# A change to a kernel

A Trainium2 kernel in raw Bass. Each change is traced through the code before it is run; then its result is given, and at the end why.

## The inputs

From the reference program:

~~~python
kernel_name = 'mk_macaron_d1_jaxref_r8_eb19ef'
_drawn_inputs = setup_inputs
def setup_inputs(seed: int=0):
    np.random.seed(seed)
    _w = jnp.asarray
    def _L0_attn_setup():
        import jax, jax.numpy as jnp
        import numpy as np
        B, T, C, H = (4, 256, 128, 16)
        D = C // H
        SCALE = float(np.sqrt(C / H))
        key = jax.random.key(seed)
        ks = jax.random.split(key, 6)
        s = 0.02
        return {'X': jax.random.normal(ks[0], (B, T, C), dtype=jnp.float32), 'Wq': jax.random.normal(ks[1], (C, C), dtype=jnp.float32) * s, 'Wk': jax.random.normal(ks[2], (C, C), dtype=jnp.float32) * s, 'Wv': jax.random.normal(ks[3], (C, C), dtype=jnp.float32) * s, 'Wo': jax.random.normal(ks[4], (C, C), dtype=jnp.float32) * s, 'bo': jax.random.normal(ks[5], (C,), dtype=jnp.float32) * s}
    _L0_attn_in = _L0_attn_setup()
    def _L0_ffn_setup():
        import jax, jax.numpy as jnp
        import numpy as np
        BLOCK = 16
        _GRID = jnp.array([0.0, 0.5, 1.0, 1.5, 2.0, 3.0, 4.0, 6.0], dtype=jnp.float32)
        _MID = jnp.array([0.25, 0.75, 1.25, 1.75, 2.5, 3.5, 5.0], dtype=jnp.float32)
        def fp4_quant_dequant(x):
            shape = x.shape
            xb = x.reshape(shape[:-1] + (shape[-1] // BLOCK, BLOCK))
            scale = jnp.max(jnp.abs(xb), axis=-1, keepdims=True) / 6.0
            scale = jnp.maximum(scale, jnp.float32(1e-12))
            xn = xb / scale
            idx = jnp.searchsorted(_MID, jnp.abs(xn))
            q = _GRID[idx] * jnp.sign(xn) * scale
            return q.reshape(shape)
        def fp4_linear(x, w):
            xq = fp4_quant_dequant(x)
            wq = fp4_quant_dequant(w)
            return jnp.einsum('bsk,nk->bsn', xq, wq)
        key = jax.random.key(seed)
        k1, k2, k3, k4 = jax.random.split(key, 4)
        H, I = (128, 352)
        x = jax.random.normal(k1, (4, 512, H), dtype=jnp.float32)
        w_gate = jax.random.normal(k2, (I, H), dtype=jnp.float32) * 0.02
        w_up = jax.random.normal(k3, (I, H), dtype=jnp.float32) * 0.02
        w_down = jax.random.normal(k4, (H, I), dtype=jnp.float32) * 0.02
        return {'x': x, 'w_gate': w_gate, 'w_up': w_up, 'w_down': w_down}
    _L0_ffn_in = _L0_ffn_setup()
    _d = {'L0_attn_X': _L0_attn_in['X'], 'L0_attn_Wq': _L0_attn_in['Wq'], 'L0_attn_Wk': _L0_attn_in['Wk'], 'L0_attn_Wv': _L0_attn_in['Wv'], 'L0_attn_Wo': _L0_attn_in['Wo'], 'L0_attn_bo': _L0_attn_in['bo'], 'L0_ffn_w_gate': _L0_ffn_in['w_gate'], 'L0_ffn_w_up': _L0_ffn_in['w_up'], 'L0_ffn_w_down': _L0_ffn_in['w_down']}
    _x0 = _d['L0_attn_X']
    _d['L0_attn_X'] = jax.random.normal(jax.random.fold_in(jax.random.key(seed), 1), (16, 256, 128), dtype=_x0.dtype)
    del _x0
    return _d
def setup_inputs(seed=0):
    import zlib
    import numpy as np
    out = dict(_drawn_inputs(seed))
    spreads = {}
    factors = {'L0_attn_Wq': 8.0,
     'L0_attn_Wk': 8.0,
     'L0_attn_Wv': 7.223,
     'L0_attn_Wo': 7.073,
     'L0_ffn_w_gate': 5.66,
     'L0_ffn_w_up': 5.501,
     'L0_ffn_w_down': 5.522}
    for name, (base, spread) in spreads.items():
        noise = np.random.default_rng([zlib.crc32(name.encode()), seed]).standard_normal(out[name].shape)
        drawn = base * np.exp(spread * noise) if base else spread * noise
        out[name] = jnp.asarray(drawn.astype(out[name].dtype))
    for name, factor in factors.items():
        out[name] = (out[name] * factor).astype(out[name].dtype)
    return out
~~~

## The kernel

This version passes the check below. Parts that the changes do not touch are left out, as marked.

~~~python
from contextlib import ExitStack
import numpy as np
import concourse.bass as bass
from concourse import mybir
F32 = mybir.dt.float32
BF16 = mybir.dt.bfloat16
I16 = mybir.dt.int16
ALU = mybir.AluOpType
ACT = mybir.ActivationFunctionType
AX_X = mybir.AxisListType.X
P = 128
T = 256
NT = T // P
H = 16
D = 8
BLOCK = 16
HG = 4
GROUPS = H // HG
CHUNKS = 3 * GROUPS
PARTS = 3
QROWS = PARTS * PARTS * D
SROWS = QROWS + PARTS
VW = 32
EPS = 1e-5
NEG = -1.0e30
SCALE_MIN = 1e-12
BELOW_ONE = float(np.float32(1.0) - np.float32(2.0) ** -24)
EXP_BITS = 0x4080
MAGIC_MUL, MAGIC_ADD = 48.0, 80.0
QSTEPS = 8
QEXPS = 6
FFN_LAG = {step: lag for lag, steps in enumerate((
# ... lines 33 to 37 left out
)) for step in steps.split()}
FFN_ORDER = "xT lnS hq lnA lnE xq gu0 xr hr h0 hT0 gu1 lnN hT1 dn h1".split()
FFN_UNROLL = 2
ATT_LAG = {step: lag for lag, steps in enumerate((
    "lnS lnA lnE",
    "lnN xT bias stack qk split",
    "v S0 S1 S2 S3 S4 S5 S6 S7",
    "S8 S9 S10 S11 nmS nm ST0",
    "ST1 ST2 ST3 ST4 ST5 AV0 ST6 ST7 AV1 ST8 ST9 ST10 ST11 AV2",
    "AV3 oT0 oT1 yT",
    "wo",
)) for step in steps.split()}
ATT_ORDER = """
ST1 ST2 S8 lnN AV3 S9 v S10 ST3 xT wo S11 nmS ST4 ST5 AV0 ST6 oT0 ST7 bias nm stack S0 qk AV1
split S1 S2 ST8 ST9 lnS S3 oT1 ST10 lnA S4 lnE ST11 S5 yT ST0 S6 AV2 S7
""".split()
ATT_UNROLL = 3
FFN_TO_ATT = [0, 0, 1, 0, 1, 0, 1, 0, 1, 1, 1, 1]
ATT_TO_FFN = [0, 0, 0, 1, 0, 1, 0, 1, 0, 1, 1]
assert sorted(FFN_ORDER) == sorted(FFN_LAG) and sorted(ATT_ORDER) == sorted(ATT_LAG)
ATT_BANK = {"xT": "at0", "qk": "at0", "v": "at1", "nm": "at1", "oT0": "at0", "oT1": "at1", "yT": "at1", "wo": "at1"}
ATT_BANK.update({f"S{c}": f"s{c % 2}" for c in range(CHUNKS)})
ATT_BANK.update({f"ST{c}": f"st{c % 2}" for c in range(CHUNKS)})
ATT_BANK.update({f"AV{g}": f"ot{g % 2}" for g in range(GROUPS)})
SERIES = {k: (k, 0, 1) for k in ("xT", "qk", "v", "nm", "yT", "wo")}
# ... lines 63 to 66 left out
def count(step, b):
    name, n, length = SERIES[step]
    return name, length * b + n + 1
# ... lines 70 to 82 left out
def first(b, n):
    return isinstance(b, int) and b < n
def wait_apart(eng, semaphore, n, passed):
    eng.wait_ge(semaphore, n)
    if not isinstance(n, int):
        eng.sem_inc(passed, 1)
class Pipeline:
    def __init__(self, order, lag, unroll, batches, steps):
        self.order, self.lag, self.unroll, self.batches, self.steps = order, lag, unroll, batches, steps
        depth = max(lag.values())
        self.start = depth + 1
        self.end = self.start + (batches - self.start) // unroll * unroll
        self.stop = batches + depth
    def iteration(self, it, turn):
        for name in self.order:
            b = it - self.lag[name]
            if name in self.steps and not (isinstance(it, int) and not 0 <= b < self.batches):
                self.steps[name](b, (turn - self.lag[name]) % self.unroll, it)
    def peeled(self, its):
        for it in its:
            self.iteration(it, it)
    def loop(self, eng):
        with eng.Fori(self.start, self.end - self.unroll + 1, self.unroll) as i:
            for u in range(self.unroll):
                self.iteration(i + u, self.start + u)
def all_phases(eng, ffn1, att, ffn2, done=0):
    ffn1.peeled(range(done, ffn1.start))
    ffn1.loop(eng)
    hand_over(ffn1, att, FFN_TO_ATT)
    att.loop(eng)
    hand_over(att, ffn2, ATT_TO_FFN)
    ffn2.loop(eng)
    ffn2.peeled(range(ffn2.end, ffn2.stop))
def hand_over(a, b, mix):
    at = [a.end, 0]
    for n in mix:
        (a, b)[n].peeled([at[n]])
        at[n] += 1
    assert at == [a.stop, b.start]
def macaron_kernel(nc, X, Wq, Wk, Wv, Wo, bo, Wg, Wu, Wd, out):
    NB, _, C = X.shape
    I = Wg.shape[0]
    KT = -(-I // P)
    KLAST = I - (KT - 1) * P
    SCALE = 1.0 / float(np.sqrt(C / H))
    LNSTEPS = 2 * NT + 1
    N_STORED = 3
    N_LOADED = 2
    assert C == P == H * D and X.shape[1] == T
    x_dram = X.rearrange("b (j p) c -> p b j c", p=P)
    out_dram = out.rearrange("b (j p) c -> p b j c", p=P)
    ctx = ExitStack()
    with ctx:
        def sb(name, shape, dt=F32):
            return ctx.enter_context(nc.sbuf_tensor(name, shape, dt))
        def sem(name):
            return ctx.enter_context(nc.semaphore(name))
        x_all = sb("x_all", [P, NB, NT, C])
        ident = sb("ident", [P, P])
        ident_bf = sb("ident_bf", [P, P], BF16)
        zeros_bf = sb("zeros_bf", [P, HG, P], BF16)
# ... lines 144 to 147 left out
        bias2 = sb("bias2", [P, NT, C])
        wqkvo = sb("wqkvo", [P, 4, C])
        wqk = sb("wqk", [P, 2, D, H])
        wguT = sb("wguT", [P, 2, I])
        wdT = sb("wdT", [P, KT, C])
        class QuantBuffers:
            def __init__(self, n, m, turns):
                self.m, self.blocks = m, m // BLOCK
                self.amax, self.inv = (sb(f"{n}_{k}", [P, m // BLOCK]) for k in ("amax", "inv"))
                self.scale = sb(f"{n}_scale", [P, turns, m // BLOCK])
                self.normed = sb(f"{n}_normed", [P, m])
                self.odd, self.exps, self.magic, self.sum = (
                    sb(f"{n}_{k}", [P, m], BF16) for k in ("odd", "exps", "magic", "sum"))
                self.grid = sb(f"{n}_grid", [P, turns, m], BF16)
                self.out = sb(f"{n}_out", [P, turns, m])
                self.step = sem(f"{n}_step")
                self.magic_ready = sem(f"{n}_magic_ready")
                self.ready = sem(f"{n}_ready")
        class NormBuffers:
            def __init__(self, n, turns):
                self.stats, self.mv = sb(f"{n}_stats", [P, NT, 6]), sb(f"{n}_mv", [P, NT, 2])
                self.var_eps, self.rstd = sb(f"{n}_var_eps", [P, NT]), sb(f"{n}_rstd", [P, NT])
                self.mean_neg = sb(f"{n}_mean_neg", [P, NT])
                self.out = sb(f"{n}_out", [P, turns, NT * C])
                self.shift = sb(f"{n}_shift", [P, NT])
                self.step = sem(f"{n}_step")
                self.rstd_ready = sem(f"{n}_rstd_ready")
                self.mean_neg_ready = sem(f"{n}_mean_neg_ready")
                self.shift_ready = sem(f"{n}_shift_ready")
                self.out_ready = sem(f"{n}_out_ready")
        wn = 3 * KT * P
        w_raw = sb("w_raw", [P, wn])
        wquant = QuantBuffers("w", wn, 1)
        fln = NormBuffers("fln", 2)
        xquant = QuantBuffers("xq", NT * C, 2)
        hquant = QuantBuffers("hq", NT * I, 2)
        f_xT = sb("f_xT", [P, 2, T])
        f_silu = sb("f_silu", [P, NT, I])
        f_h = sb("f_h", [P, NT, I])
        f_hT = sb("f_hT", [P, KT, T])
        aln = NormBuffers("aln", 1)
        a_xT = sb("a_xT", [P, T])
        qk_rest = sb("qk_rest", [P, 2 * T])
        qk_parts = sb("qk_parts", [P, ATT_UNROLL, PARTS, 2 * T], BF16)
        q_stack = sb("q_stack", [P, ATT_UNROLL, H, T], BF16)
        k_stack = sb("k_stack", [P, ATT_UNROLL, H, T], BF16)
        v_stack = sb("v_stack", [P, ATT_UNROLL, NT, H, VW])
        nm = sb("nm", [P, NT, H])
        nm_rest = sb("nm_rest", [P, NT, H])
        nm_parts = sb("nm_parts", [P, NT, PARTS, H], BF16)
        nmT = sb("nmT", [PARTS * H, ATT_UNROLL, T], BF16)
        probs = sb("probs", [P, CHUNKS, 512])
        oT = sb("oT", [P, ATT_UNROLL, GROUPS, T])
        row_inv = sb("row_inv", [P, NT, H])
        y = sb("y", [P, NT, C])
        yT = sb("yT", [P, T])
        q_dram = nc.dram_tensor("q_parts", (ATT_UNROLL, PARTS, D, H, T), BF16, kind="Internal").ap()
        k_dram = nc.dram_tensor("k_parts", (ATT_UNROLL, 2 * PARTS - 1, D, H, T), BF16, kind="Internal").ap()
        banks = [ctx.enter_context(nc.psum_tensor(f"bank{i}", [P, 512], F32)) for i in range(8)]
        s0, s1, st0, st1, ot0, ot1, at0, at1 = banks
        att_ps = {"s0": s0, "s1": s1, "st0": st0, "st1": st1, "ot0": ot0, "ot1": ot1, "at0": at0, "at1": at1}
        class FfnBanks:
            def __init__(self, gate, up, xT, hT, dn):
                self.gate, self.up, self.xT, self.hT, self.dn = gate, up, xT, hT, dn
        ffn1_ps = FfnBanks(gate=(at0, s0), up=(at1, s1), xT=st0, hT=(ot0, ot1), dn=st1)
        ffn2_ps = FfnBanks(gate=(s0, st0), up=(s1, st1), xT=ot0, hT=(ot1, at0), dn=at1)
        X_CHUNKS = [(0, 2), (2, NB)]
        x_loaded = [sem(f"x_loaded{i}") for i in range(len(X_CHUNKS))]
        w_cleared, w_loaded, wa_loaded, bias_loaded = sem("w_cleared"), sem("w_loaded"), sem("wa_loaded"), sem("bias_loaded")
        wqk_ready, consts, ones_ready, ones_stacked = sem("wqk_ready"), sem("consts"), sem("ones_ready"), sem("ones_stacked")
        wT_filled, wT_read = sem("wT_filled"), sem("wT_read")
        f_xT_filled, f_xT_read = sem("f_xT_filled"), sem("f_xT_read")
# ... lines 220 to 226 left out
        filled = {k: sem(f"{k}_filled") for k in series}
        taken = {k: sem(f"{k}_taken") for k in series}
        parts1_ready, parts2_ready, parts3_ready = (
            sem("parts1_ready"), sem("parts2_ready"), sem("parts3_ready"))
        parts_stored, stacks_loaded, bias_added = sem("parts_stored"), sem("stacks_loaded"), sem("bias_added")
# ... lines 232 to 234 left out
        CONSTS = 10
        block = ctx.enter_context(nc.Block())
        @block.sync
        def _(sp):
            def load_x(n):
                lo, hi = X_CHUNKS[n]
                sp.dma_start(x_all[:, lo:hi], x_dram[:, lo:hi]).then_inc(x_loaded[n], 16)
# ... lines 242 to 253 left out
            sp.dma_start(k_stack[QROWS:SROWS, :, :, :].rearrange("p s h t -> p (s h) t"),
                         ones[:, :].unsqueeze(1).to_broadcast([PARTS, ATT_UNROLL * H, T])).then_inc(ones_stacked, 16)
            def stack(b, s, it):
                wait_apart(sp, parts3_ready, b + 1, passed_sp)
                if not first(b, 1):
                    wait_apart(sp, stacks_loaded, 16 * N_LOADED * b, passed_sp)
                for parts, first_part, n, lo in ((q_dram, 0, PARTS, 0), (k_dram, 0, PARTS, T), (k_dram, PARTS, PARTS - 1, T)):
                    sp.dma_start(parts[s, first_part:first_part + n].rearrange("i d h t -> (d h) i t"),
                                 qk_parts[:, s, 0:n, lo:lo + T]).then_inc(parts_stored, 16)
                wait_apart(sp, parts_stored, 16 * N_STORED * (b + 1), passed_sp)
                if not first(b, ATT_UNROLL):
                    wait_apart(sp, filled["ST"], CHUNKS * (b - ATT_UNROLL + 1), passed_sp)
                part = D * H * T
                for stack, parts, apart in ((q_stack, q_dram[s], 0), (k_stack, k_dram[s], part)):
                    turns = bass.AP(parts.tensor, parts.offset, [[H * T, PARTS * D], [apart, PARTS], [1, H * T]])
                    sp.dma_start(stack[0:QROWS, s], turns).then_inc(stacks_loaded, 16)
            def load_nm(b, s, it):
                wait_apart(sp, taken["nm"], b + 1, passed_sp)
                if not first(b, ATT_UNROLL):
                    wait_apart(sp, filled["ST"], CHUNKS * (b - ATT_UNROLL + 1), passed_sp)
                sp.dma_start(q_stack[QROWS:SROWS, s, :, :], nmT[:, s, :]).then_inc(nm_loaded, 16)
            att = Pipeline(ATT_ORDER, ATT_LAG, ATT_UNROLL, NB, {"stack": stack, "nm": load_nm})
# ... lines 276 to 283 left out
        def _(pool):
# ... lines 285 to 306 left out
            def rescale(q, n, s):
                pool.wait_ge(q.step, QSTEPS * (n + 1))
                nc.gpsimd.tensor_tensor(
                    q.out[:, s, :].rearrange("p (n k) -> p n k", k=BLOCK), q.grid[:, s, :].rearrange("p (n k) -> p n k", k=BLOCK),
                    q.scale[:, s, :].unsqueeze(2).to_broadcast([P, q.blocks, BLOCK]), ALU.mult).then_inc(q.ready, 1)
            def ffn(base, ps):
                def x_rescale(b, s, it):
                    if base or not first(b, 2):
                        pool.wait_ge(f_xT_filled, b + base - 1)
                    rescale(xquant, b + base, s)
                def h_rescale(b, s, it):
                    if base or not first(b, 2):
                        pool.wait_ge(hT_filled[NT - 1], b + base - 1)
                    rescale(hquant, b + base, s)
                steps = {"lnE": lambda b, s, it: inverse_std(fln, b + base), "xr": x_rescale, "hr": h_rescale}
                return Pipeline(FFN_ORDER, FFN_LAG, FFN_UNROLL, NB, steps)
            def third_parts(b, s, it):
                pool.wait_ge(parts2_ready, b + 1)
                nc.gpsimd.tensor_tensor(qk_parts[:, s, 2, :], qk_rest[:, :], qk_parts[:, s, 1, :],
                                        ALU.subtract).then_inc(parts3_ready, 1)
            def bias(b, s, it):
                pool.wait_ge(aln.out_ready, NT * (b + 1))
                nc.gpsimd.tensor_tensor(x_all[:, b, :, :], x_all[:, b, :, :], bias2[:, :, :], ALU.add).then_inc(bias_added, 1)
            def mask(c):
                r = c % 3
                heads, stride = (2, T) if r < 2 else (HG, P)
                def f(b, s, it):
                    wait_apart(pool, taken["ST"], CHUNKS * b + c + 1, passed_pool)
                    v = probs[:, c, :].rearrange("p (h q) -> p h q", q=stride)[:, :, 0:P]
                    nc.gpsimd.affine_select(out=v, in_=v, compare_op=ALU.is_ge, fill=0.0, base=0,
                                            pattern=[[0, heads], [1, P]], channel_multiplier=-1).then_inc(masked, 1)
                return f
# ... lines 339 to 351 left out
        def _(act):
            def norm_apply(ln, turn, n, b, out_used):
                act.wait_ge(ln.shift_ready, n + 1)
                if out_used:
                    act.wait_ge(*out_used)
                for j in range(NT):
                    nc.scalar.activation(ln.out[:, turn, C * j:C * j + C], x_all[:, b, j, :], ACT.Identity,
                                         scale=ln.rstd[:, j:j + 1], bias=ln.shift[:, j:j + 1]).then_inc(ln.out_ready, 1)
            def magic(q, n):
                act.wait_ge(q.step, QSTEPS * n + QEXPS)
                nc.scalar.activation(q.magic[:, :], q.exps[:, :], ACT.Copy, scale=MAGIC_MUL, bias=MAGIC_ADD).then_inc(q.magic_ready, 1)
            def ffn(base, ps):
                def magic_weights(b, s, it):
                    if not base and first(b, 1):
                        magic(wquant, 0)
                def x_norm(b, s, it):
                    norm_apply(fln, s, b + base, b, (xquant.step, QSTEPS * (b + base - 1)) if base or not first(b, 2) else None)
                def down(b, s, it):
                    act.wait_ge(dn_filled, b + base + 1)
                    nc.scalar.copy(x_all[:, b, :, :].rearrange("p j c -> p (j c)"), ps.dn[:, 0:NT * C]).then_inc(x_ready, 1)
                def x_copy(b, s, it):
                    act.wait_ge(f_xT_filled, b + base + 1)
                    if base or not first(b, 2):
                        act.wait_ge(gu_filled[NT - 1], b + base - 1)
                    nc.scalar.copy(f_xT[:, s, :], ps.xT[:, 0:T]).then_inc(f_xT_read, 1)
                def gate_silu(j):
                    def f(b, s, it):
                        act.wait_ge(gu_filled[j], b + base + 1)
                        if base or not first(b, 1):
                            act.wait_ge(h_ready[j], b + base)
                        nc.scalar.activation(f_silu[:, j, :], ps.gate[j][:, 0:I], ACT.Silu).then_inc(silu_ready[j], 1)
                    return f
                def h_copy(j):
                    def f(b, s, it):
                        act.wait_ge(hT_filled[j], b + base + 1)
                        if base or not first(b, 1):
                            act.wait_ge(dn_filled, b + base)
                        cols = slice(P * j, P * j + P)
                        nc.scalar.copy(f_hT[:, 0:KT - 1, cols],
                                       ps.hT[j][:, 0:(KT - 1) * P].rearrange("p (t c) -> p t c", c=P)).then_inc(hT_read[j], 1)
                        nc.scalar.copy(f_hT[0:KLAST, KT - 1, cols], ps.hT[j][0:KLAST, (KT - 1) * P:KT * P]).then_inc(hT_read[j], 1)
                    return f
# ... lines 394 to 398 left out
            def wait_filled(step, b):
                k, n = count(step, b)
                act.wait_ge(filled[k], n)
                return att_ps[ATT_BANK[step]], taken[k]
            def a_norm(b, s, it):
                norm_apply(aln, 0, b, b, (filled["xT"], b) if not first(b, 1) else None)
            def a_x_copy(b, s, it):
                ps, done = wait_filled("xT", b)
                if not first(b, 1):
                    act.wait_ge(filled["v"], b)
                nc.scalar.copy(a_xT[:, :], ps[:, 0:T]).then_inc(done, 1)
            def first_parts(b, s, it):
                ps, _ = wait_filled("qk", b)
                if not first(b, ATT_UNROLL):
                    act.wait_ge(parts_stored, 16 * N_STORED * (b - ATT_UNROLL + 1))
                nc.scalar.copy(qk_parts[:, s, 0, :], ps[:, :]).then_inc(parts1_ready, 1)
            def second_parts(b, s, it):
                act.wait_ge(taken["qk"], b + 1)
                nc.scalar.copy(qk_parts[:, s, 1, :], qk_rest[:, :]).then_inc(parts2_ready, 1)
            def v_copy(b, s, it):
                ps, done = wait_filled("v", b)
                if first(b, 1):
                    act.wait_ge(consts, CONSTS)
                if not first(b, ATT_UNROLL):
                    act.wait_ge(filled["AV"], GROUPS * (b - ATT_UNROLL + 1))
                nc.scalar.copy(v_stack[:, s, :, :, 0:D],
                               ps[:, 0:T].rearrange("p (j h d) -> p j h d", j=NT, d=D)).then_inc(done, 1)
            def nm_copy(b, s, it):
                ps, done = wait_filled("nm", b)
                if not first(b, ATT_UNROLL):
                    act.wait_ge(nm_loaded, 16 * (b - ATT_UNROLL + 1))
                nc.scalar.copy(nmT[:, s, :], ps[0:PARTS * H, 0:P].bitcast(BF16)).then_inc(done, 1)
            def exp(c):
                g = c // 3
                def f(b, s, it):
                    ps, done = wait_filled(f"ST{c}", b)
                    if not first(b, 1):
                        act.wait_ge(filled["AV"], GROUPS * (b - 1) + g + 1)
                    nc.scalar.activation(probs[:, c, :], ps[:, :], ACT.Exp, scale=SCALE).then_inc(done, 1)
                return f
            def o_copy(g):
                def f(b, s, it):
                    ps, done = wait_filled(f"AV{g}", b)
                    if not first(b, 2):
                        act.wait_ge(filled["oT"], NT * (b - 1))
                    nc.scalar.copy(oT[:, s, g, :], ps[:, 0:T]).then_inc(done, 1)
                return f
            def y_copy(b, s, it):
                ps, done = wait_filled("yT", b)
                if not first(b, 1):
                    act.wait_ge(filled["wo"], b)
                nc.scalar.copy(yT[:, :], ps[:, 0:T]).then_inc(done, 1)
            ffn1, ffn2 = ffn(0, ffn1_ps), ffn(NB, ffn2_ps)
            act.wait_ge(consts, 1)
            nc.scalar.activation(f_silu[:, 0, 0:NT], half_power[:, :], ACT.Silu)
            ffn1.peeled([0, 1])
            act.wait_ge(wT_filled, 1)
            for n in range(2):
                nc.scalar.copy(wguT[:, n, :], banks[n][:, 0:I]).then_inc(wT_read, 1)
            nc.scalar.mul(wdT[:, 0:KT - 1, :], banks[3][:, 0:(KT - 1) * C].rearrange("p (t c) -> p t c", c=C), 0.5).then_inc(wT_read, 1)
            nc.scalar.mul(wdT[0:KLAST, KT - 1, :], banks[3][0:KLAST, (KT - 1) * C:KT * C], 0.5).then_inc(wT_read, 1)
# ... lines 460 to 464 left out
        def _(dve):
# ... lines 466 to 469 left out
                def wait(q, n, k):
                    dve.wait_ge(q.step, QSTEPS * n + k)
                def blocks(q, src):
                    return src.rearrange("p (n k) -> p n k", k=BLOCK)
# ... lines 474 to 507 left out
            def norm_stats(ln, n, b):
                for j in range(NT):
                    nc.vector.bn_stats(ln.stats[:, j, :], x_all[:, b, j, :]).then_inc(ln.step, 1)
            def norm_aggregate(ln, n):
                wait_apart(dve, ln.step, LNSTEPS * n + NT, passed_dve)
                if not first(n, 1):
                    wait_apart(dve, ln.shift_ready, n, passed_dve)
                for j in range(NT):
                    nc.vector.bn_aggr(ln.mv[:, j, :], ln.stats[:, j, :]).then_inc(ln.step, 1)
            def norm_variance(ln, n):
                dve.wait_ge(ln.step, LNSTEPS * n + 2 * NT)
                nc.vector.tensor_scalar(ln.var_eps[:, :], ln.mv[:, :, 1], EPS, None, ALU.add).then_inc(ln.step, 1)
            def quantise_weights(x_job):
                dve.wait_ge(w_loaded, 16 * 5)
                dve.wait_ge(w_cleared, 3)
                quantise((wquant, 0, 0, w_raw[:, :], None), x_job)
            def round_weights(x_job):
                q = wquant
                round_fp4((q, 0, 0), x_job)
                dve.wait_ge(q.step, QSTEPS)
                nc.vector.tensor_tensor(q.out[:, 0, :].rearrange("p (n k) -> p n k", k=BLOCK),
                                        q.grid[:, 0, :].rearrange("p (n k) -> p n k", k=BLOCK),
                                        q.scale[:, 0, :].unsqueeze(2).to_broadcast([P, q.blocks, BLOCK]), ALU.mult).then_inc(q.ready, 1)
            def ffn(base, ps):
                def x_stats(b, s, it):
                    if base:
                        dve.wait_ge(taken["wo"], b + 1)
                    elif isinstance(b, int):
                        for n, (lo, hi) in enumerate(X_CHUNKS):
                            if lo == b:
                                dve.wait_ge(x_loaded[n], 16)
                    norm_stats(fln, b + base, b)
                def x_job(b, s):
                    dve.wait_ge(fln.out_ready, NT * (b + base + 1))
                    return (xquant, s, b + base, fln.out[:, s, :],
                            (xquant.ready, b + base - 1) if base or not first(b, 2) else None)
                def h_job(b, s):
                    for j in range(NT):
                        dve.wait_ge(h_ready[j], b + base + 1)
                    return (hquant, s, b + base, f_h[:, :, :].rearrange("p j i -> p (j i)"),
                            (hquant.ready, b + base - 1) if base or not first(b, 2) else None)
                ahead = FFN_LAG["hq"] - FFN_LAG["xq"]
                def quantise_x(b, s, it):
                    if not base and first(b, 1):
                        quantise_weights(x_job(b, s))
                    elif first(b, ahead):
                        quantise(x_job(b, s))
                def round_x(b, s, it):
                    if not base and first(b, 1):
                        round_weights((xquant, s, b))
                    elif first(b, ahead):
                        round_fp4((xquant, s, b + base))
                def alone(b):
                    return isinstance(b, int) and b + ahead >= NB
                def quantise_both(b, s, it):
                    if alone(b):
                        quantise(h_job(b, s))
                    else:
                        quantise(h_job(b, s), x_job(b + ahead, (s + ahead) % FFN_UNROLL))
                def round_both(b, s, it):
                    if alone(b):
                        round_fp4((hquant, s, b + base))
                    else:
                        round_fp4((xquant, (s + ahead) % FFN_UNROLL, b + base + ahead), (hquant, s, b + base))
                def gate_up(j):
                    def f(b, s, it):
                        n = b + base
                        dve.wait_ge(silu_ready[j], n + 1)
                        if base or not first(b, 1):
                            dve.wait_ge(hquant.step, QSTEPS * n)
                        nc.vector.tensor_tensor(f_h[:, j, :], f_silu[:, j, :], ps.up[j][:, 0:I], ALU.mult).then_inc(h_ready[j], 1)
                    return f
# ... lines 580 to 584 left out
            def wait_filled(step, b):
                k, n = count(step, b)
                dve.wait_ge(filled[k], n)
                return att_ps[ATT_BANK[step]], taken[k]
            def a_stats(b, s, it):
                dve.wait_ge(x_ready, b + 1)
                norm_stats(aln, b, b)
            def rest(b, s, it):
                dve.wait_ge(parts1_ready, b + 1)
                if not first(b, 1):
                    dve.wait_ge(parts3_ready, b)
                nc.vector.tensor_tensor(qk_rest[:, :], att_ps[ATT_BANK["qk"]][:, :], qk_parts[:, s, 0, :],
                                        ALU.subtract).then_inc(taken["qk"], 1)
            def row_max(c):
                def f(b, s, it):
                    ps, done = wait_filled(f"S{c}", b)
                    if c == 0 and not first(b, 1):
                        dve.wait_ge(nm_step, 4 * b)
                    j, h0, n = (0, 4 * c, 4) if c < 4 else (1, 2 * (c - 4), 2)
                    nc.vector.tensor_reduce(nm[:, j, h0:h0 + n], ps[:, :].rearrange("p (h k) -> p h k", h=n), AX_X,
                                            ALU.max, negate=True).then_inc(done, 1)
                return f
            def split_max(b, s, it):
                dve.wait_ge(taken["S"], CHUNKS * (b + 1))
                if not first(b, 1):
                    dve.wait_ge(filled["nm"], b)
# ... lines 611 to 617 left out
            def normalise(j):
                def f(b, s, it):
                    ps, done = wait_filled(f"oT{j}", b)
                    v = ps[:, :].rearrange("p (h w) -> p h w", w=VW)
                    if not first(b, 1):
                        dve.wait_ge(filled["yT"], b)
                    nc.vector.reciprocal(row_inv[:, j, :], v[:, :, D]).then_inc(inv_ready, 1)
                    dve.wait_ge(inv_ready, NT * b + j + 1)
                    nc.vector.tensor_tensor(y[:, j, :].rearrange("p (h d) -> p h d", d=D), v[:, :, 0:D],
                                            row_inv[:, j, :].unsqueeze(2).to_broadcast([P, H, D]), ALU.mult).then_inc(done, 1)
                return f
            def wo_add(b, s, it):
                ps, done = wait_filled("wo", b)
                dve.wait_ge(bias_added, b + 1)
                xb = x_all[:, b, :, :].rearrange("p j c -> p (j c)")
                nc.vector.tensor_tensor(xb, ps[:, 0:NT * C], xb, ALU.add).then_inc(done, 1)
# ... lines 634 to 640 left out
        def _(pe):
# ... lines 642 to 648 left out
            for t in range(KT):
                rows = P if t < KT - 1 else KLAST
                last = nc.tensor.transpose(banks[3][0:rows, C * t:C * t + C], wt[:, 2 * KT + t, 0:rows], ident[:, :])
            last.then_inc(wT_filled, 1)
            pe.wait_ge(wT_read, 4)
            def ffn(base, ps):
                def x_transpose(b, s, it):
                    n = b + base
                    if base and first(b, 1):
                        pe.wait_ge(taken["AV"], GROUPS * NB)
                    pe.wait_ge(xquant.ready, n + 1)
                    if base or not first(b, 1):
                        pe.wait_ge(f_xT_read, n)
                    for j in range(NT):
                        last = nc.tensor.transpose(ps.xT[:, P * j:P * j + P], xquant.out[:, s, C * j:C * j + C], ident[:, :])
                    last.then_inc(f_xT_filled, 1)
                def gate_up(j):
                    def f(b, s, it):
                        n = b + base
                        if base and first(b, 1):
                            pe.wait_ge(taken["S"], CHUNKS * NB)
                            pe.wait_ge(taken["ST"], CHUNKS * NB)
                        pe.wait_ge(f_xT_read, n + 1)
                        if base or not first(b, 1):
                            pe.wait_ge(h_ready[j], n)
                        x = f_xT[:, s, P * j:P * j + P]
                        nc.tensor.matmul(ps.gate[j][:, 0:I], x, wguT[:, 0, :], start=True, stop=True)
                        nc.tensor.matmul(ps.up[j][:, 0:I], x, wguT[:, 1, :], start=True, stop=True).then_inc(gu_filled[j], 1)
                    return f
                def h_transpose(j):
                    def f(b, s, it):
                        n = b + base
                        if base and j and first(b, 1):
                            pe.wait_ge(taken["wo"], NB)
                        pe.wait_ge(hquant.ready, n + 1)
                        if base or not first(b, 1):
                            pe.wait_ge(hT_read[j], 2 * n)
                        for t in range(KT):
                            k = P if t < KT - 1 else KLAST
                            last = nc.tensor.transpose(ps.hT[j][0:k, P * t:P * t + P],
                                                       hquant.out[:, s, I * j + P * t:I * j + P * t + k], ident[:, :])
                        last.then_inc(hT_filled[j], 1)
                    return f
                def down(b, s, it):
                    n = b + base
                    if base or not first(b, 1):
                        pe.wait_ge(x_ready, n)
                    for j in range(NT):
                        pe.wait_ge(hT_read[j], 2 * (n + 1))
                        for t in range(KT):
                            k = P if t < KT - 1 else KLAST
                            last = nc.tensor.matmul(ps.dn[:, C * j:C * j + C], f_hT[0:k, t, P * j:P * j + P], wdT[0:k, t, :],
                                                    start=(t == 0), stop=False)
                        last = nc.tensor.matmul(ps.dn[:, C * j:C * j + C], ident[:, :], x_all[:, b, j, :], start=False, stop=True)
                    last.then_inc(dn_filled, 1)
                steps = {"xT": x_transpose, "dn": down}
                for j in range(NT):
                    steps.update({f"gu{j}": gate_up(j), f"hT{j}": h_transpose(j)})
                return Pipeline(FFN_ORDER, FFN_LAG, FFN_UNROLL, NB, steps)
            def bank_for(step, b, it):
                user = bank_user_before(step, it, NB)
                if user:
                    k, n = count(*user)
                    pe.wait_ge(taken[k], n)
                elif ATT_BANK[step] in ("at0", "at1", "s0", "s1"):
                    for ready in h_ready:
                        pe.wait_ge(ready, NB)
                else:
                    pe.wait_ge(x_ready, NB)
                return att_ps[ATT_BANK[step]], filled[SERIES[step][0]]
            def a_x_transpose(b, s, it):
                ps, done = bank_for("xT", b, it)
                pe.wait_ge(aln.out_ready, NT * (b + 1))
                for j in range(NT):
                    last = nc.tensor.transpose(ps[:, P * j:P * j + P], aln.out[:, 0, C * j:C * j + C], ident[:, :])
                last.then_inc(done, 1)
            def qk(b, s, it):
                ps, done = bank_for("qk", b, it)
                if first(b, 1):
                    pe.wait_ge(wqk_ready, 1)
                pe.wait_ge(taken["xT"], b + 1)
                for n in range(2):
                    last = nc.tensor.matmul(ps[:, T * n:T * n + T], wqk[:, n].rearrange("c d h -> c (d h)"), a_xT[:, :], start=True, stop=True)
                last.then_inc(done, 1)
            def v(b, s, it):
                ps, done = bank_for("v", b, it)
                pe.wait_ge(taken["xT"], b + 1)
                for j in range(NT):
                    last = nc.tensor.matmul(ps[:, C * j:C * j + C], a_xT[:, P * j:P * j + P], wqkvo[:, 2, :], start=True, stop=True)
                last.then_inc(done, 1)
# ... lines 739 to 741 left out
                def f(b, s, it):
                    ps, done = bank_for(f"S{c}", b, it)
                    if c == 0:
                        pe.wait_ge(stacks_loaded, 16 * N_LOADED * (b + 1))
                    nc.tensor.matmul(ps[:, :].rearrange("p (h k) -> p h k", h=n)[:, :, keys - P:keys], ident_bf[:, :],
                                     causal[:, 0:n, :], start=True, stop=False, skip_group_check=True)
                    for h in range(n):
                        last = nc.tensor.matmul(ps[:, keys * h:keys * h + keys], q_stack[0:QROWS, s, h0 + h, P * j:P * j + P],
                                                k_stack[0:QROWS, s, h0 + h, 0:keys], start=False, stop=(h == n - 1),
                                                skip_group_check=True)
                    last.then_inc(done, 1)
                return f
            def nm_transpose(b, s, it):
                ps, done = bank_for("nm", b, it)
                wait_apart(pe, nm_step, 4 * (b + 1), passed_pe)
                o = ps[0:PARTS * H, 0:P].bitcast(BF16)
                for j in range(NT):
                    last = nc.tensor.transpose(o[:, P * j:P * j + P], nm_parts[:, j, :, :].rearrange("p i h -> p (i h)"), ident_bf[:, :])
                last.then_inc(done, 1)
            def scores_T(c):
                g, r = c // 3, c % 3
                def f(b, s, it):
                    ps, done = bank_for(f"ST{c}", b, it)
                    if c == 0 and first(b, 1):
                        pe.wait_ge(ones_stacked, 16)
                    if c == 0:
                        pe.wait_ge(nm_loaded, 16 * (b + 1))
                    heads, k0, q0 = (range(2 * r, 2 * r + 2), 0, 0) if r < 2 else (range(HG), P, P)
                    w = T - q0
                    for n, h in enumerate(heads):
                        last = nc.tensor.matmul(ps[:, w * n:w * n + w], k_stack[0:SROWS, s, HG * g + h, k0:k0 + P],
                                                q_stack[0:SROWS, s, HG * g + h, q0:T], start=True, stop=True)
                    last.then_inc(done, 1)
                return f
            def attend(g):
                def f(b, s, it):
                    ps, done = bank_for(f"AV{g}", b, it)
                    if g == 0:
                        pe.wait_ge(taken["v"], b + 1)
                    pe.wait_ge(masked, CHUNKS * b + 3 * g + 3)
                    slot = 3 * g
                    for h in range(HG):
                        nc.tensor.matmul(ps[VW * h:VW * h + VW, 0:T], v_stack[:, s, 0, HG * g + h, :],
                                         probs[:, slot + h // 2, T * (h % 2):T * (h % 2) + T], start=True, stop=False,
                                         skip_group_check=True)
                    for h in range(HG):
                        last = nc.tensor.matmul(ps[VW * h:VW * h + VW, P:T], v_stack[:, s, 1, HG * g + h, :],
                                                probs[:, slot + 2, P * h:P * h + P], start=False, stop=True,
                                                skip_group_check=True)
                    last.then_inc(done, 1)
                return f
            def o_transpose(j):
                def f(b, s, it):
                    ps, done = bank_for(f"oT{j}", b, it)
                    pe.wait_ge(taken["AV"], GROUPS * (b + 1))
                    for g in range(GROUPS):
                        last = nc.tensor.transpose(ps[:, P * g:P * g + P], oT[:, s, g, P * j:P * j + P], ident[:, :])
                    last.then_inc(done, 1)
                return f
            def y_transpose(b, s, it):
                ps, done = bank_for("yT", b, it)
                pe.wait_ge(taken["oT"], NT * (b + 1))
                for j in range(NT):
                    last = nc.tensor.transpose(ps[:, P * j:P * j + P], y[:, j, :], ident[:, :])
                last.then_inc(done, 1)
            def wo(b, s, it):
                ps, done = bank_for("wo", b, it)
                pe.wait_ge(taken["yT"], b + 1)
                for j in range(NT):
                    last = nc.tensor.matmul(ps[:, C * j:C * j + C], yT[:, P * j:P * j + P], wqkvo[:, 3, :], start=True, stop=True)
                last.then_inc(done, 1)
# ... lines 813 to 818 left out
_INS = ["L0_attn_X", "L0_attn_Wq", "L0_attn_Wk", "L0_attn_Wv", "L0_attn_Wo", "L0_attn_bo",
        "L0_ffn_w_gate", "L0_ffn_w_up", "L0_ffn_w_down"]
def kernel(**inputs):
# ... lines 822 to 827 left out
    for name in _INS:
        a = _np.ascontiguousarray(inputs[name])
        arrays[f"in_{name}_dram"] = a
        args.append(nc.dram_tensor(f"in_{name}_dram", a.shape, _mybir.dt.from_np(a.dtype), kind="ExternalInput").ap())
    shape = inputs["L0_attn_X"].shape
    args.append(nc.dram_tensor("out_0_dram", shape, _mybir.dt.float32, kind="ExternalOutput").ap())
# ... lines 834 to 837 left out
~~~

## The check

Each version is built for the chip and then run in the instruction-level simulator with its race detector on. The run must end, and the outputs must be finite and agree with the reference within bounds. A version can fail by a data race, a semaphore race, a deadlock, NaN or inf, wrong values, a read of memory that it has not written, or a refusal by the build. The simulator fills memory that was never written with NaN and refuses most reads of bytes that still belong to an earlier tile.

## Change 1, to the kernel above

~~~diff
--- before.py
+++ after.py
@@ -41,7 +41,8 @@
 ATT_LAG = {step: lag for lag, steps in enumerate((
     "lnS lnA lnE",
     "lnN xT bias stack qk split",
-    "v S0 S1 S2 S3 S4 S5 S6 S7",
+    "v",
+    "S0 S1 S2 S3 S4 S5 S6 S7",
     "S8 S9 S10 S11 nmS nm ST0",
     "ST1 ST2 ST3 ST4 ST5 AV0 ST6 ST7 AV1 ST8 ST9 ST10 ST11 AV2",
     "AV3 oT0 oT1 yT",
@@ -51,9 +52,11 @@
 ST1 ST2 S8 lnN AV3 S9 v S10 ST3 xT wo S11 nmS ST4 ST5 AV0 ST6 oT0 ST7 bias nm stack S0 qk AV1
 split S1 S2 ST8 ST9 lnS S3 oT1 ST10 lnA S4 lnE ST11 S5 yT ST0 S6 AV2 S7
 """.split()
-ATT_UNROLL = 3
-FFN_TO_ATT = [0, 0, 1, 0, 1, 0, 1, 0, 1, 1, 1, 1]
-ATT_TO_FFN = [0, 0, 0, 1, 0, 1, 0, 1, 0, 1, 1]
+ATT_UNROLL = 4
+PART_TURNS = 2
+OT_TURNS = 2
+FFN_TO_ATT = [0, 1, 0, 0, 1, 0, 1, 0, 1, 1, 1, 1, 1]
+ATT_TO_FFN = [0, 0, 0, 1, 0, 1, 0, 1, 0, 1, 0, 1]
 assert sorted(FFN_ORDER) == sorted(FFN_LAG) and sorted(ATT_ORDER) == sorted(ATT_LAG)
 ATT_BANK = {"xT": "at0", "qk": "at0", "v": "at1", "nm": "at1", "oT0": "at0", "oT1": "at1", "yT": "at1", "wo": "at1"}
 ATT_BANK.update({f"S{c}": f"s{c % 2}" for c in range(CHUNKS)})
@@ -133,8 +136,8 @@
     out_dram = out.rearrange("b (j p) c -> p b j c", p=P)
     ctx = ExitStack()
     with ctx:
-        def sb(name, shape, dt=F32):
-            return ctx.enter_context(nc.sbuf_tensor(name, shape, dt))
+        def sb(name, shape, dt=F32, home=ctx):
+            return home.enter_context(nc.sbuf_tensor(name, shape, dt))
         def sem(name):
             return ctx.enter_context(nc.semaphore(name))
         x_all = sb("x_all", [P, NB, NT, C])
@@ -151,15 +154,15 @@
         wguT = sb("wguT", [P, 2, I])
         wdT = sb("wdT", [P, KT, C])
         class QuantBuffers:
-            def __init__(self, n, m, turns):
+            def __init__(self, n, m, turns, home=ctx):
                 self.m, self.blocks = m, m // BLOCK
-                self.amax, self.inv = (sb(f"{n}_{k}", [P, m // BLOCK]) for k in ("amax", "inv"))
-                self.scale = sb(f"{n}_scale", [P, turns, m // BLOCK])
-                self.normed = sb(f"{n}_normed", [P, m])
+                self.amax, self.inv = (sb(f"{n}_{k}", [P, m // BLOCK], F32, home) for k in ("amax", "inv"))
+                self.scale = sb(f"{n}_scale", [P, turns, m // BLOCK], F32, home)
+                self.normed = sb(f"{n}_normed", [P, m], F32, home)
                 self.odd, self.exps, self.magic, self.sum = (
-                    sb(f"{n}_{k}", [P, m], BF16) for k in ("odd", "exps", "magic", "sum"))
-                self.grid = sb(f"{n}_grid", [P, turns, m], BF16)
-                self.out = sb(f"{n}_out", [P, turns, m])
+                    sb(f"{n}_{k}", [P, m], BF16, home) for k in ("odd", "exps", "magic", "sum"))
+                self.grid = sb(f"{n}_grid", [P, turns, m], BF16, home)
+                self.out = sb(f"{n}_out", [P, turns, m], F32, home)
                 self.step = sem(f"{n}_step")
                 self.magic_ready = sem(f"{n}_magic_ready")
                 self.ready = sem(f"{n}_ready")
@@ -176,8 +179,11 @@
                 self.shift_ready = sem(f"{n}_shift_ready")
                 self.out_ready = sem(f"{n}_out_ready")
         wn = 3 * KT * P
-        w_raw = sb("w_raw", [P, wn])
-        wquant = QuantBuffers("w", wn, 1)
+        weights_only = ExitStack()
+        w_raw, wquant = sb("w_raw", [P, wn], home=weights_only), QuantBuffers("w", wn, 1, weights_only)
+        weights_only.close()
+        probs = sb("probs", [P, CHUNKS, 512])
+        oT = sb("oT", [P, OT_TURNS, GROUPS, T])
         fln = NormBuffers("fln", 2)
         xquant = QuantBuffers("xq", NT * C, 2)
         hquant = QuantBuffers("hq", NT * I, 2)
@@ -188,7 +194,7 @@
         aln = NormBuffers("aln", 1)
         a_xT = sb("a_xT", [P, T])
         qk_rest = sb("qk_rest", [P, 2 * T])
-        qk_parts = sb("qk_parts", [P, ATT_UNROLL, PARTS, 2 * T], BF16)
+        qk_parts = sb("qk_parts", [P, PART_TURNS, PARTS, 2 * T], BF16)
         q_stack = sb("q_stack", [P, ATT_UNROLL, H, T], BF16)
         k_stack = sb("k_stack", [P, ATT_UNROLL, H, T], BF16)
         v_stack = sb("v_stack", [P, ATT_UNROLL, NT, H, VW])
@@ -196,8 +202,6 @@
         nm_rest = sb("nm_rest", [P, NT, H])
         nm_parts = sb("nm_parts", [P, NT, PARTS, H], BF16)
         nmT = sb("nmT", [PARTS * H, ATT_UNROLL, T], BF16)
-        probs = sb("probs", [P, CHUNKS, 512])
-        oT = sb("oT", [P, ATT_UNROLL, GROUPS, T])
         row_inv = sb("row_inv", [P, NT, H])
         y = sb("y", [P, NT, C])
         yT = sb("yT", [P, T])
@@ -209,8 +213,8 @@
         class FfnBanks:
             def __init__(self, gate, up, xT, hT, dn):
                 self.gate, self.up, self.xT, self.hT, self.dn = gate, up, xT, hT, dn
-        ffn1_ps = FfnBanks(gate=(at0, s0), up=(at1, s1), xT=st0, hT=(ot0, ot1), dn=st1)
-        ffn2_ps = FfnBanks(gate=(s0, st0), up=(s1, st1), xT=ot0, hT=(ot1, at0), dn=at1)
+        ffn1_ps = FfnBanks(gate=(st0, s0), up=(at1, s1), xT=at0, hT=(ot0, ot1), dn=st1)
+        ffn2_ps = FfnBanks(gate=(s1, st1), up=(st0, ot0), xT=s0, hT=(ot1, at0), dn=at1)
         X_CHUNKS = [(0, 2), (2, NB)]
         x_loaded = [sem(f"x_loaded{i}") for i in range(len(X_CHUNKS))]
         w_cleared, w_loaded, wa_loaded, bias_loaded = sem("w_cleared"), sem("w_loaded"), sem("wa_loaded"), sem("bias_loaded")
@@ -259,7 +263,7 @@
                     wait_apart(sp, stacks_loaded, 16 * N_LOADED * b, passed_sp)
                 for parts, first_part, n, lo in ((q_dram, 0, PARTS, 0), (k_dram, 0, PARTS, T), (k_dram, PARTS, PARTS - 1, T)):
                     sp.dma_start(parts[s, first_part:first_part + n].rearrange("i d h t -> (d h) i t"),
-                                 qk_parts[:, s, 0:n, lo:lo + T]).then_inc(parts_stored, 16)
+                                 qk_parts[:, s % PART_TURNS, 0:n, lo:lo + T]).then_inc(parts_stored, 16)
                 wait_apart(sp, parts_stored, 16 * N_STORED * (b + 1), passed_sp)
                 if not first(b, ATT_UNROLL):
                     wait_apart(sp, filled["ST"], CHUNKS * (b - ATT_UNROLL + 1), passed_sp)
@@ -322,7 +326,7 @@
                 return Pipeline(FFN_ORDER, FFN_LAG, FFN_UNROLL, NB, steps)
             def third_parts(b, s, it):
                 pool.wait_ge(parts2_ready, b + 1)
-                nc.gpsimd.tensor_tensor(qk_parts[:, s, 2, :], qk_rest[:, :], qk_parts[:, s, 1, :],
+                nc.gpsimd.tensor_tensor(qk_parts[:, s % PART_TURNS, 2, :], qk_rest[:, :], qk_parts[:, s % PART_TURNS, 1, :],
                                         ALU.subtract).then_inc(parts3_ready, 1)
             def bias(b, s, it):
                 pool.wait_ge(aln.out_ready, NT * (b + 1))
@@ -409,12 +413,12 @@
                 nc.scalar.copy(a_xT[:, :], ps[:, 0:T]).then_inc(done, 1)
             def first_parts(b, s, it):
                 ps, _ = wait_filled("qk", b)
-                if not first(b, ATT_UNROLL):
-                    act.wait_ge(parts_stored, 16 * N_STORED * (b - ATT_UNROLL + 1))
-                nc.scalar.copy(qk_parts[:, s, 0, :], ps[:, :]).then_inc(parts1_ready, 1)
+                if not first(b, PART_TURNS):
+                    act.wait_ge(parts_stored, 16 * N_STORED * (b - PART_TURNS + 1))
+                nc.scalar.copy(qk_parts[:, s % PART_TURNS, 0, :], ps[:, :]).then_inc(parts1_ready, 1)
             def second_parts(b, s, it):
                 act.wait_ge(taken["qk"], b + 1)
-                nc.scalar.copy(qk_parts[:, s, 1, :], qk_rest[:, :]).then_inc(parts2_ready, 1)
+                nc.scalar.copy(qk_parts[:, s % PART_TURNS, 1, :], qk_rest[:, :]).then_inc(parts2_ready, 1)
             def v_copy(b, s, it):
                 ps, done = wait_filled("v", b)
                 if first(b, 1):
@@ -439,9 +443,9 @@
             def o_copy(g):
                 def f(b, s, it):
                     ps, done = wait_filled(f"AV{g}", b)
-                    if not first(b, 2):
-                        act.wait_ge(filled["oT"], NT * (b - 1))
-                    nc.scalar.copy(oT[:, s, g, :], ps[:, 0:T]).then_inc(done, 1)
+                    if not first(b, OT_TURNS):
+                        act.wait_ge(filled["oT"], NT * (b - OT_TURNS + 1))
+                    nc.scalar.copy(oT[:, s % OT_TURNS, g, :], ps[:, 0:T]).then_inc(done, 1)
                 return f
             def y_copy(b, s, it):
                 ps, done = wait_filled("yT", b)
@@ -593,7 +597,7 @@
                 dve.wait_ge(parts1_ready, b + 1)
                 if not first(b, 1):
                     dve.wait_ge(parts3_ready, b)
-                nc.vector.tensor_tensor(qk_rest[:, :], att_ps[ATT_BANK["qk"]][:, :], qk_parts[:, s, 0, :],
+                nc.vector.tensor_tensor(qk_rest[:, :], att_ps[ATT_BANK["qk"]][:, :], qk_parts[:, s % PART_TURNS, 0, :],
                                         ALU.subtract).then_inc(taken["qk"], 1)
             def row_max(c):
                 def f(b, s, it):
@@ -655,7 +659,7 @@
                 def x_transpose(b, s, it):
                     n = b + base
                     if base and first(b, 1):
-                        pe.wait_ge(taken["AV"], GROUPS * NB)
+                        pe.wait_ge(taken["S"], CHUNKS * NB)
                     pe.wait_ge(xquant.ready, n + 1)
                     if base or not first(b, 1):
                         pe.wait_ge(f_xT_read, n)
@@ -666,8 +670,8 @@
                     def f(b, s, it):
                         n = b + base
                         if base and first(b, 1):
-                            pe.wait_ge(taken["S"], CHUNKS * NB)
                             pe.wait_ge(taken["ST"], CHUNKS * NB)
+                            pe.wait_ge(taken["AV"], GROUPS * NB - 1)
                         pe.wait_ge(f_xT_read, n + 1)
                         if base or not first(b, 1):
                             pe.wait_ge(h_ready[j], n)
@@ -678,8 +682,9 @@
                 def h_transpose(j):
                     def f(b, s, it):
                         n = b + base
-                        if base and j and first(b, 1):
-                            pe.wait_ge(taken["wo"], NB)
+                        if base and first(b, 1):
+                            pe.wait_ge(taken["AV"], GROUPS * NB)
+                            pe.wait_ge(taken["oT"], NT * NB - 1)
                         pe.wait_ge(hquant.ready, n + 1)
                         if base or not first(b, 1):
                             pe.wait_ge(hT_read[j], 2 * n)
@@ -693,6 +698,8 @@
                     n = b + base
                     if base or not first(b, 1):
                         pe.wait_ge(x_ready, n)
+                    if base and first(b, 1):
+                        pe.wait_ge(taken["wo"], NB)
                     for j in range(NT):
                         pe.wait_ge(hT_read[j], 2 * (n + 1))
                         for t in range(KT):
@@ -710,7 +717,9 @@
                 if user:
                     k, n = count(*user)
                     pe.wait_ge(taken[k], n)
-                elif ATT_BANK[step] in ("at0", "at1", "s0", "s1"):
+                elif ATT_BANK[step] == "at0":
+                    pe.wait_ge(f_xT_read, NB)
+                elif ATT_BANK[step] in ("at1", "s0", "s1"):
                     for ready in h_ready:
                         pe.wait_ge(ready, NB)
                 else:
@@ -795,7 +804,7 @@
                     ps, done = bank_for(f"oT{j}", b, it)
                     pe.wait_ge(taken["AV"], GROUPS * (b + 1))
                     for g in range(GROUPS):
-                        last = nc.tensor.transpose(ps[:, P * g:P * g + P], oT[:, s, g, P * j:P * j + P], ident[:, :])
+                        last = nc.tensor.transpose(ps[:, P * g:P * g + P], oT[:, s % OT_TURNS, g, P * j:P * j + P], ident[:, :])
                     last.then_inc(done, 1)
                 return f
             def y_transpose(b, s, it):
~~~

### Trace

1. Hunks in order.
- `ATT_LAG`: `v` stays at lag 2; every later step moves down one, so `wo` has lag 7.
- `ATT_UNROLL` 4, new `PART_TURNS = OT_TURNS = 2`, both hand-over lists changed.
- `sb` and `QuantBuffers` take `home`; `w_raw` and `wquant` go in a stack that is closed at once, then `probs` and `oT` are allocated.
- `qk_parts` has 2 turns, `oT` 2; their accesses use `s % 2` and the matching waits change.
- FFN banks permuted in both phases.
- First-batch waits of FFN2 on PE: `x_transpose`, `gate_up`, `h_transpose`, `down`.
- `bank_for`: at0 waits `f_xT_read`; at1, s0 and s1 keep `h_ready`.

2. Pipeline arithmetic, NB = 16. Attention depth is 7: start 8, end 8+8//4*4 = 16, stop 23. The old FFN lists give an FFN start of 5, so end 15 and stop 20. New `FFN_TO_ATT`: five zeros (20-15) and eight ones. New `ATT_TO_FFN`: seven zeros (23-16) and five ones. The asserts in `hand_over` hold. In the loop the turn is 8+u, so s = b mod 4 in the peeled and looped parts alike, and s % 2 = b mod 2.

3. Do looped waits go below zero, since `first` is false there? At it = 8: `stack` b=7, `v` b=6, `load_nm` b=4, AV0 b=3, AV3 b=2, `wo` b=1. `nm_copy` waits 16*(4-4+1)=16; `o_copy` of AV3 waits 2*(2-2+1)=2. All are positive.

4. Space per partition. Weight buffers: 4608 + 3*288 + 4608 + 4*2304 + 2304 + 4608 = 26208 bytes. `probs` plus `oT` take 24576 + 8192 = 32768 over the same bytes, if the closed stack frees them. The rest changes by +8192 (q_stack) +8192 (k_stack) +4096 (v_stack) +512 (nmT) -3072 (qk_parts) -4096 (oT). With the overlap the total falls by 12384 bytes, so space is no obstacle.

5. Can `probs` be written while weights are still in use? `exp` is on ACT, which executed `act.wait_ge(wT_filled, 1)` long before. `wT_filled` comes from the last PE transpose of `wt`; PE matmuls complete in program order, as the Trainium skill's TensorE page states. `round_weights` waits `q.step` at QSTEPS before its last multiply, so the earlier DVE steps and the loads (`w_loaded`, `w_cleared`) precede it. PE's wait on the weights is left out. `exp` then waits `filled["ST"]`, later on PE. `oT` follows `probs`. Each chunk of `probs` is fully written (2*256 or 4*128 = 512 columns) before its mask or matmul. No stale byte is read.

6. `qk_parts`, two turns: `first_parts(b)` waits 48*(b-1), all three stores of b-2. SP waits 48*(b+1) inside each `stack`, so stores of two batches do not share the count. `rest` and `third_parts` read the slot before `parts3_ready`, which precedes those stores. Is there a cycle? At it = b+1 ACT waits for stores of `stack(b-2)`, issued in it = b-1. SP then has only `stack(b-3)` before it, waiting for ST of b-7, which is in it = b-2. The chain points backwards and closes.

7. `q_stack`/`k_stack`, four turns: `stack(b)` waits `filled["ST"]` 12*(b-3), that is ST11 of b-4, in it = b+1. ST0 has the smaller lag but follows ST11 in the order, so counts stay in series. S of b-4 is earlier on PE. ST11 there depends on the nm load of b-4 from it = b, before this `stack` on SP. `load_nm(b)` and `nm_copy(b)` likewise wait for b-4. Two nm loads in flight? `nm_transpose(b)` follows ST0(b-1) on PE, which waited 16*b, so load b-1 landed first.

8. `v_stack`: `v_copy(b)` waits 4*(b-3) AVs; AV3 of b-4 is in it = b+2 and stands before `v` in the order. The memsets for its ones and zeros are in left-out lines under `CONSTS = 10`; whether they cover four turns in one instruction is not printed and is not guessed at. `oT`: `o_copy(b)` waits 2*(b-1), the transposes of b-2; PE reads slot b mod 2 after `taken["AV"]` 4*(b+1).

9. FFN lags, partly left out. ACT runs `ffn1.peeled([0, 1])` before the weight copies, and PE waits `wT_read` 4 before any FFN step, so xT must have lag at least 2. The passing order put attention it 1, waiting `h_ready` 16, after FFN it 17, so gate, h and xT have lag at most 2. Hence xT, gu and h sit at 2. The data chain then puts hq and hT at 3 or later, and `dn` ends the chain; with depth 4 it is naturally at 4.

10. FFN1 to attention, order F15 A0 F16 F17 A1 F18 A2 F19 A3 A4. The eight FFN1 banks are distinct. at0 held xT only: attention xT in A1 waits `f_xT_read` 16, whose copy of b=15 is in F17. at1 (up0), s0 (gate1) and s1 (up1) wait both `h_ready` 16, and h follows silu and the up read. st0 (gate0), st1 (dn), ot0 and ot1 (hT) wait `x_ready` 16, after everything else; ST0 is in A4, after F19. Weight transposes use banks 3 and (through the copies) 0 and 1, all released by `wT_read`.

11. Attention to FFN2, order A16 A17 A18 F0 A19 F1 A20 F2 A21 F3 A22 F4. The eight FFN2 banks are distinct.
- xT in s0, F2: waits `taken["S"]` 192; S11 of b=15 is in A19.
- gates s1, st1, ups st0, ot0, F2: S already waited on PE; `taken["ST"]` 192 and `taken["AV"]` 63 are met by A20 (63rd is AV2, last user of ot0).
- hT in ot1, at0, not before F3: `taken["AV"]` 64 and `taken["oT"]` 31; oT0 of b=15 is the 31st, in A21, last at0 user.
- `dn` in at1: `taken["wo"]` 16, `wo` of b=15 in A22. Were `dn` at lag 3, F3 would wait on an instruction behind it on PE. Step 9 places it at 4, so F4 comes after A22.

12. Attention's own bank rotation comes from `bank_user_before`, left out; it takes the step and `it`, and relative order among at0 and at1 users stays xT, oT0, qk and v, wo, nm, oT1, yT. In the loop each earlier user has b of at least 1. `probs` still waits AV of b-1, with both lags moved together; `nm` still has nmS before S0.

13. No fault found. The riskiest new access is `exp` writing `probs` over the weight buffers, closed by `act.wait_ge(wT_filled, 1)`; next is `dn` on at1, closed by `pe.wait_ge(taken["wo"], NB)`. The residue is left-out code: constants for a fourth `v_stack` turn, and the FFN lag of `dn`. The forecast is a pass.

Verdict before the run: it passes the check (chance of passing: 86 in 100).

### Result

The version passed the check. It also gave the right result on a Trainium2 chip.

## Why change 1 passed

A near version failed with a data race:

~~~text
RaceCondition: Single-core race (core 0)
WRITE(w_out) without proper synchronization with prior op READ(fln_var_eps) which is Pool instruction #22, but this WRITE is only synchronized with Pool instructions through #17.
Prior Instruction I-339 :  PL TensorTensor wait:S[fln_out_ready]>=2 out=[dt.float32@fln_rstd_set:[[2, 128], [1, 2]]] in=[dt.float32@fln_var_eps_set:[[2, 128], [1, 2]], dt.float32@half_power_set:[[2, 128], [1, 2]]] op=AluOpType.pow  update:S[fln_rstd_ready]++1
[cut]
~~~

From that version to this one:

~~~diff
--- before.py
+++ after.py
@@ -56,5 +56,5 @@
 PART_TURNS = 2
 OT_TURNS = 2
-FFN_TO_ATT = [0, 1, 0, 1, 0, 1, 0, 1, 0, 1, 1, 1, 1]
+FFN_TO_ATT = [0, 1, 0, 0, 1, 0, 1, 0, 1, 1, 1, 1, 1]
 ATT_TO_FFN = [0, 0, 0, 1, 0, 1, 0, 1, 0, 1, 0, 1]
 assert sorted(FFN_ORDER) == sorted(FFN_LAG) and sorted(ATT_ORDER) == sorted(ATT_LAG)
@@ -184,4 +184,5 @@
         weights_only.close()
         probs = sb("probs", [P, CHUNKS, 512])
+        oT = sb("oT", [P, OT_TURNS, GROUPS, T])
         fln = NormBuffers("fln", 2)
         xquant = QuantBuffers("xq", NT * C, 2)
@@ -202,5 +203,4 @@
         nm_parts = sb("nm_parts", [P, NT, PARTS, H], BF16)
         nmT = sb("nmT", [PARTS * H, ATT_UNROLL, T], BF16)
-        oT = sb("oT", [P, OT_TURNS, GROUPS, T])
         row_inv = sb("row_inv", [P, NT, H])
         y = sb("y", [P, NT, C])
~~~

The place most likely to break is the end of the freed weight region. `weights_only.close()` hands those bytes to the next allocations while the weights are still live during FFN1's first batches.

The weight buffers total 26208 bytes per partition, and `w_out` is the last 4608, offsets 21600 to 26208, if they are packed without padding. `probs` covers only 24576 and leaves a tail of 1632. `oT = sb("oT", [P, OT_TURNS, GROUPS, T])`, placed directly after it, covers the next 8192. Everything over the weights is therefore attention data, first written by ACT behind `act.wait_ge(wT_filled, 1)`.

In the near version `oT` stood further down, so `fln = NormBuffers("fln", 2)` followed `probs`. After `stats` (48 bytes) and `mv` (16), `var_eps` would lie inside `w_out`. The message names that pair: WRITE(`w_out`) against the Pool READ(`fln_var_eps`), #22, with ordering only through #17. The write is likely the last multiply in `round_weights`. The read waits `fln_out_ready` >= 2, so it belongs to FFN1's batch 1.

The rule comes from the code and the message: buffers sharing bytes need ordered uses, and FFN1's norm buffers run alongside weight quantisation.

The trace in hindsight. The forecast was right. Steps 4 and 5 decided it: they give 26208 against 32768 and name the `wT_filled` wait. They never say that `probs` alone falls 1632 bytes short, nor that `fln` must lie beyond the weights, so the real risk was closed only in part.

Step 6 is false in "SP then has only `stack(b-3)` before it": `load_nm(b-5)` also stands on SP in the same iteration, before `stack(b-2)`, since the order reads `nm stack`. It waits for `taken["nm"]` of b-5 and ST of b-9, so the conclusion stands.

Step 9 inferred left-out FFN lags; step 8 left open the constants of the fourth `v_stack` turn, and step 12 `bank_user_before`. The run found no fault there.

To carry over. When a freed buffer's bytes are reused while its contents are still live, add up which later allocations cover all of it, to the last byte, and check that each one's first use is ordered after the old buffer's last use.
